# A change to a kernel

A Trainium2 kernel in raw Bass. Each change is traced through the code before it is run; then its result is given, and at the end why.

## The inputs

From the reference program:

~~~python
kernel_name = 'mk_flamingo_gated_d1_seqx_r4_717db2'
~~~

The reference program's inputs, by name, type and shape:

~~~text
x: float32 [4, 1024, 256]
ctx_1024: float32 [4, 64, 256]
g_xattn: float32 [1]
g_ffn: float32 [1]
L0_xattn_w_qs: float32 [16, 256, 64]
L0_xattn_w_ks: float32 [16, 256, 64]
L0_xattn_w_vs: float32 [16, 256, 64]
L0_xattn_w_proj: float32 [256, 1024]
L0_xattn_b_proj: float32 [256]
L0_ffn_gate_w: float32 [8, 256]
L0_ffn_w1: float32 [8, 256, 1024]
L0_ffn_w2: float32 [8, 1024, 256]
~~~

## The kernel

This version passes the check below. Parts that the changes do not touch are left out, as marked.

~~~python
from contextlib import ExitStack
import numpy as np
import concourse.bass as bass
from concourse import mybir
F32 = mybir.dt.float32
F16 = mybir.dt.float16
U32 = mybir.dt.uint32
I32 = mybir.dt.int32
ACT = mybir.ActivationFunctionType
ALU = mybir.AluOpType
AX = mybir.AxisListType
P = 128
# ... lines 13 to 18 left out
TG = 4
# ... lines 20 to 27 left out
ROW = D + 2
# ... lines 29 to 44 left out
def after(eng, sem, count):
    if isinstance(count, int) and count <= 0:
        return
    eng.wait_ge(sem, count)
def build(nc, x, ctxt, g_xattn, g_ffn, wq, wk, wv, wproj, bproj, gate, w1, w2, out):
# ... lines 50 to 55 left out
    with ExitStack() as keep:
# ... lines 57 to 71 left out
        carry.rec = carried("rec_odd", [P, 2, TG, ROW], F32)
        carry.slot = carried("slot_odd", [P, 2, TG], U32)
# ... lines 74 to 90 left out
        carry.before = carried("before", [P, P], F16)
# ... lines 92 to 172 left out
def place_rows(nc, dve, job_ps, r, s, carry, g):
    dve.wait_ge(s.pos_mm, g + 1)
    after(dve, s.pos_read, g)
# ... lines 176 to 184 left out
def record_weights(nc, dve, r, s, carry, g, rec):
    dve.wait_ge(s.lean_done, g + 1)
    nc.vector.tensor_scalar(rec[:, 0, :, D + 1], r.lean[:, :], carry.halves[:, 0:1], carry.halves[:, 0:1], ALU.mult, ALU.add)
    nc.vector.tensor_scalar(rec[:, 1, :, D + 1], r.lean[:, :], carry.halves[:, 1:2], carry.halves[:, 0:1], ALU.mult, ALU.add)
    nc.vector.tensor_copy(rec[:, :, :, D].bitcast(U32), carry.tok_ids[:, :].unsqueeze(1).broadcast_to([P, 2, TG]))
def row_numbers(nc, dve, r, s, carry, g, slot):
    dve.wait_ge(s.route_ops, g * ROUTE + 6)
    with nc.allow_low_precision(reason="one term of each sum is not zero: a row number, exact in float32"):
        nc.vector.tensor_reduce(slot[:, :, :], r.mask[:, :, :, :], AX.X, ALU.add)
    nc.vector.tensor_scalar(carry.tok_ids[:, :], carry.tok_ids[:, :], float(G), None, ALU.add).then_inc(s.slots_done, 1)
def attention(nc, ctx, dram, carry, weights):
    ident = carry.ident
    gate_t, ones, before, iota_e, tok_ids, minus_half = (
        carry.gate_t, carry.ones, carry.before, carry.iota_e, carry.tok_ids, carry.minus_half)
# ... lines 199 to 238 left out
    rec = [sb("rec_even", [P, 2, TG, ROW], F32), carry.rec]
    slot = [sb("slot_even", [P, 2, TG], U32), carry.slot]
# ... lines 241 to 267 left out
    records_in = [sem(f"records_in{i}") for i in range(2)]
# ... lines 269 to 317 left out
    def _(sp):
# ... lines 319 to 329 left out
        def load_w1(e):
            after(sp, split_lo, WC * e - WC // 2)
            sp.dma_start(stage[:, 0:WN // 2].rearrange("p (k f) -> p k f", k=KD),
                         at(dram["w1"], e, "o d f -> (o d) f").rearrange("(k p) f -> p k f", p=P)).then_inc(stage_in[0], 16)
        def load_w2(e):
            after(sp, split_lo, WC * e)
# ... lines 336 to 354 left out
        def load_first_blocks(blocks):
            if blocks[0] == 0:
                sp.wait_ge(table_ops, 12)
                sp.wait_ge(records_in[0], 16 + 32 * TG * (B - 1))
                sp.wait_ge(records_in[1], 16 + 32 * TG * (B - 2))
# ... lines 360 to 402 left out
    def _(pe):
# ... lines 404 to 429 left out
        def project_v(part):
            c, h = part // 2, part % 2
            pe.wait_ge(wv_in, 16)
            after(pe, v_placed, part - 1)
# ... lines 434 to 438 left out
        def project_q(g, p, par):
            n = pair_no(g, p)
            after(pe, q_sb, n)
# ... lines 442 to 459 left out
        def scores(b, n, p):
# ... lines 461 to 463 left out
            after(pe, s_sub, n)
# ... lines 465 to 470 left out
        def transpose_probs(n, p):
            pe.wait_ge(p_nrm, n + 1)
            after(pe, e_sb, n)
# ... lines 474 to 478 left out
        def probs_v(b, n, p):
# ... lines 480 to 486 left out
            after(pe, r_mul, n)
# ... lines 488 to 491 left out
        def project_out(g, n, p):
# ... lines 493 to 498 left out
            if p == 0:
                after(pe, x1_done, g)
# ... lines 501 to 514 left out
        def x2_transpose(g, par, k):
            pe.wait_ge(ln2_done, g + 1)
            for t in range(TG):
                last = nc.tensor.transpose(job_ps[:, t * P:(t + 1) * P], rec[par][:, 0, t, k * P:(k + 1) * P], ident[:, :])
# ... lines 519 to 587 left out
    def _(act):
# ... lines 589 to 592 left out
        def ln1_apply(g, par, tiles=range(TG)):
            if tiles[0] == 0:
                act.wait_ge(ln1_shift, g)
                after(act, xt_tp, 2 * g)
# ... lines 597 to 629 left out
        def copy_q(n, p):
# ... lines 631 to 635 left out
            after(act, r_mul, n - NP + 1)
            nc.scalar.mul(q32[:, p, :], q_ps[:, :], 1.0 / WS).then_inc(q_sb, 1)
        def probs_out(n, p):
            act.wait_ge(pt_mm, n + 1)
            after(act, ot_mm, n - 1)
            nc.scalar.copy(e32[:, p % 2, :], pt_ps[:, :]).then_inc(e_sb, 1)
        def exps(n, p):
            act.wait_ge(s_sub, n + 1)
            after(act, p_nrm, n - 1)
            nc.scalar.activation(ex[:, p % 2].rearrange("p t m -> p (t m)"),
                                 ssub[:, p % 2].rearrange("p t h m -> p (t h m)"), ACT.Exp).then_inc(e_x, 1)
        def product_hi(n, p):
            act.wait_ge(r_mul, n + 1)
            after(act, pj_mm, n - 1)
            nc.scalar.copy(r_h[:, p % 2, :], r32[:, p % 2, :]).then_inc(r_hi, 1)
        def x2_copy(g, k):
            act.wait_ge(x2_tp, 2 * g + k + 1)
            if k == 0:
                after(act, routed.lg_mm, g)
# ... lines 655 to 658 left out
        def ln2_apply(g, par, scattered, tiles=range(TG)):
            if tiles[0] == 0:
                act.wait_ge(ln2_shift, g + 1)
                after(act, records_in[par], scattered)
            for t in tiles:
                last = nc.scalar.activation(by_block(rec[par][:, 0, t, 0:D]), xres[par][:, t, :].rearrange("p (k a j) -> p k a j", k=KD, j=SQ), ACT.Identity,
# ... lines 665 to 667 left out
        def second_record(g, par):
            act.wait_ge(ln2_done, g + 1)
            nc.scalar.copy(rec[par][:, 1, :, 0:D], rec[par][:, 0, :, 0:D]).then_inc(rec_done, 1)
# ... lines 671 to 742 left out
    def _(dve):
# ... lines 744 to 750 left out
        def ln1_moments(g):
            dve.wait_ge(ln1_ops, 3 * g + 1)
            after(dve, xn_done, g)
# ... lines 754 to 801 left out
        def score_sub(n, p):
            dve.wait_ge(s_max, n + 1)
            after(dve, e_x, n - 1)
            nc.vector.tensor_tensor(ssub[:, p % 2], s_ps[:, :, :, :],
                                    smax[:, p % 2].unsqueeze(3).broadcast_to([P, TG, 2, M]), ALU.subtract).then_inc(s_sub, 1)
        def exp_sum(n, p):
# ... lines 808 to 810 left out
            after(dve, p_nrm, n - 1)
            nc.vector.reciprocal(rinv[:, p % 2], esum[:, p % 2]).then_inc(e_inv, 1)
        def times_q(n, p):
            dve.wait_ge(ot_mm, n + 1)
            dve.wait_ge(q_sb, n + 1)
            after(dve, r_lo, min(n - 1, NS - 2) if isinstance(n, int) else n - 1)
# ... lines 817 to 845 left out
        def early_table(i):
            first_past = past[:, 0:FIRST, :]
            after(dve, table_ops, i - 1)
# ... lines 849 to 895 left out
        def between(g, k, p, gap):
# ... lines 897 to 923 left out
            if p == 5:
                if gap == 1:
                    count_rows(nc, dve, job_ps, routed, carry, g - 2)
                if gap == 2:
                    record_weights(nc, dve, route, routed, carry, g - 2, rec[k])
                if gap == 3:
                    pick_rows(nc, dve, route, routed, g - 2)
                if gap == 4:
                    row_numbers(nc, dve, route, routed, carry, g - 2, slot[k])
# ... lines 933 to 1023 left out
    def _(pool):
# ... lines 1025 to 1055 left out
        def normalize(n, p):
            pool.wait_ge(e_inv, n + 1)
            after(pool, pt_mm, n - 1)
# ... lines 1059 to 1063 left out
        def scatter(g, par, i):
            if i == 0:
                pool.wait_ge(routed.slots_done, g + 1)
                pool.wait_ge(rec_done, g + 1)
                nc.gpsimd.tensor_tensor(wait_mark[:, 1:2], wait_mark[:, 0:1], wait_mark[:, 0:1], ALU.add)
            c, t = i // TG, i % TG
            pool.indirect_dma_start(records, bass.IndirectOffsetOnAxis(slot[par][:, c, t:t + 1], 0),
                                    rec[par][:, c, t, :], None).then_inc(records_in[par], 16)
        def step(g, k, p, pairs_back=LAST):
# ... lines 1073 to 1079 left out
            if p >= 5 and known(g, 2):
                scatter(g - 2, k, p - 5)
            if p < 5 and known(g, 3):
                scatter(g - 3, 1 - k, p + 3)
            if pairs_back >= 5:
                product_lo(n - 5, (p - 5) % NP)
        for g in range(GB + 1):
            for p in range(NP):
                step(g, g % 2, p, pairs_back=min(LAST, g * NP + p))
                if g == 0 and p == 2:
                    pool.wait_ge(consts_set, CONSTS)
                    pool.indirect_dma_start(dram["out"], bass.IndirectOffsetOnAxis(pad_rec[:, D:D + 1].bitcast(U32), 0), pad_rec[:, 0:D],
                                            None).then_inc(records_in[0], 16)
                    pool.indirect_dma_start(records, bass.IndirectOffsetOnAxis(spare_slot[:, :], 0), pad_rec[:, :],
                                            None).then_inc(records_in[1], 16)
# ... lines 1095 to 1103 left out
        pool.wait_ge(records_in[0], 16 + 32 * TG * (B - 1))
        pool.wait_ge(records_in[1], 16 + 32 * TG * (B - 2) + 16 * (2 * TG - LEFT))
def experts(nc, ctx, dram, carry, loads_base, weights):
# ... lines 1107 to 1127 left out
    rec = [sb("last_rec", [P, 2, TG, ROW], F32), carry.rec]
    slot = [sb("last_slot", [P, 2, TG], U32), carry.slot]
# ... lines 1130 to 1143 left out
    x1_stored, carried_in, records_in, pads_in = (sem(f"last_{n}") for n in ("x1_stored", "carried_in", "records_in", "pads_in"))
    TABLE = 19
    loads = sem("weight_loads")
    meta_done, w1_ready, h_mm, h_act, h_hi, h_lo, y_mm, y_out, added = (sem(n) for n in (
        "meta_done", "w1_ready", "h_mm", "h_act", "h_hi", "h_lo", "y_mm", "y_out", "added"))
# ... lines 1149 to 1179 left out
    def _(sp):
# ... lines 1181 to 1195 left out
        sp.wait_ge(records_in, 2 * 2 * TG * 16)
        sp.wait_ge(added, 16 * NB)
    @block.tensor
    def _(pe):
        def hidden(i, r):
            pe.wait_ge(x_lo, i + 1)
            after(pe, h_act, i - 1)
# ... lines 1203 to 1210 left out
        def down(i, r, e):
            pe.wait_ge(h_lo, i + 1)
            after(pe, y_out, i - 1)
# ... lines 1214 to 1224 left out
        def routing(j, i):
            if i in (2, 3):
                k = i - 2
                if k == 0:
                    pe.wait_ge(ln2_done, j + 1)
                    after(pe, routed.pos_read, j)
                else:
                    pe.wait_ge(x2_copied, 2 * j + 1)
                for t in range(TG):
                    last = nc.tensor.transpose(job_ps[:, t * P:(t + 1) * P], rec[j][:, 0, t, k * P:(k + 1) * P], ident[:, :])
# ... lines 1235 to 1248 left out
    def _(act):
# ... lines 1250 to 1255 left out
        def x_high(i, r):
            act.wait_ge(x_turned, i + 1)
            after(act, h_mm, i - 1)
            nc.scalar.copy(xt_h[:, r % 2], xt[:, :, :]).then_inc(x_hi, 1)
        def silu(i, r):
            act.wait_ge(h_mm, i + 1)
            after(act, h_lo, i - 1)
            nc.scalar.activation(hid[:, r % 2], h_ps[r % 2][:, :, :], ACT.Silu, scale=1.0 / WS).then_inc(h_act, 1)
        def weigh(i, r):
            act.wait_ge(y_mm, i + 1)
            act.wait_ge(meta_done, i + 1)
            after(act, added, (i - 1) * 16)
# ... lines 1268 to 1276 left out
        def routing(j, i):
            if i == 1:
# ... lines 1279 to 1281 left out
                for t in range(TG):
                    last = nc.scalar.activation(by_block(rec[j][:, 0, t, 0:D]), carry.x1[j][:, t, :].rearrange("p (k a j) -> p k a j", k=KD, j=SQ), ACT.Identity,
                                                bias=shift[:, j, t:t + 1], scale=rstd[:, j, t:t + 1])
                last.then_inc(ln2_done, 1)
            if i in (2, 3):
                act.wait_ge(x2_tp, KD * j + i - 1)
                if i == 2:
                    after(act, routed.lg_mm, j)
                nc.scalar.copy(x2t[:, i - 2, :], job_ps[:, :]).then_inc(x2_copied, 1)
            if i == 4:
                nc.scalar.copy(rec[j][:, 1, :, 0:D], rec[j][:, 0, :, 0:D]).then_inc(rec_done, 1)
# ... lines 1293 to 1295 left out
        def everything_there():
            act.wait_ge(table_ops, TABLE)
            act.wait_ge(carried_in, 16 * LEFT)
            act.wait_ge(records_in, 2 * 2 * TG * 16)
# ... lines 1300 to 1303 left out
    def _(dve):
        def turn_x(i, r):
            dve.wait_ge(rows_in[r], block_loads(i, r))
            after(dve, x_hi, i)
            after(dve, x_lo, i)
            turn_rows(nc, xt, rows, r).then_inc(x_turned, 1)
        def copy_meta(i, r):
            dve.wait_ge(rows_in[r], block_loads(i, r))
            after(dve, added, (i - RB + 1) * 16)
            nc.vector.tensor_copy(meta[:, r, :], meta_in[:, r, :]).then_inc(meta_done, 1)
        def x_low(i, r):
            dve.wait_ge(x_hi, i + 1)
            after(dve, h_mm, i - 1)
            nc.vector.tensor_tensor(xt_l[:, r % 2], xt[:, :, :], xt_h[:, r % 2], ALU.subtract).then_inc(x_lo, 1)
        def take_w1(i, r, e):
            dve.wait_ge(loads, e * (16 * LOADS) + 1)
            after(dve, h_mm, i - 1)
            nc.vector.tensor_copy(w1_now[:, r % 2], weights[:, bass.ds(e, 1), :, 0:KD * F].rearrange("p o s n -> p (o s) n")).then_inc(w1_ready, 1)
        def split_h(i, r):
            dve.wait_ge(h_act, i + 1)
            after(dve, y_mm, i - 1)
# ... lines 1325 to 1362 left out
        def late_table(i):
            dve.wait_ge(table_ops, i - 1)
            if i == 2:
                op = nc.vector.tensor_tensor(under[:, :, :], carry.steps_128[:, :, :], count1[:, :].unsqueeze(2).broadcast_to([1, E, T // P]), ALU.is_lt)
            if i == 3:
                op = nc.vector.tensor_reduce(blocks[:, :], under[:, :, :], AX.X, ALU.add)
            if i == 4:
                op = nc.vector.tensor_tensor(taken[:, :], carry.full[:, :], carry.full_ends[:, :], ALU.subtract)
            if i == 5:
                op = nc.vector.tensor_scalar(taken[:, :], taken[:, :], float(SAFE), 0.0, ALU.add, ALU.max)
            if i == 6:
                op = nc.vector.tensor_tensor(taken[:, :], taken[:, :], carry.full[:, :], ALU.min)
            if i == 7:
                op = nc.vector.tensor_tensor(left[:, :], blocks[:, :], taken[:, :], ALU.subtract)
            if i == 8:
                op = nc.vector.tensor_tensor(cum[:, :, :], carry.upto[:, :, :], left[:, :].unsqueeze(1).broadcast_to([1, E, E]), ALU.mult)
            if i == 9:
                op = nc.vector.tensor_reduce(ends[:, :], cum[:, :, :], AX.X, ALU.add)
            if i == 10:
                op = nc.vector.tensor_copy(jump[:, :], blocks[:, :])
            if i == 11:
                op = nc.vector.tensor_tensor(jump[:, 0:E - 1], blocks[:, 0:E - 1], taken[:, 1:E], ALU.subtract)
            if i == 12:
                op = nc.vector.tensor_tensor(past[:, :, :], carry.block_no[:, 0:LATE, :], ends[:, :].unsqueeze(1).broadcast_to([1, LATE, E]), ALU.is_ge)
            if i == 13:
                op = nc.vector.tensor_reduce(blk_e[:, :], past[:, :, :], AX.X, ALU.add)
            if i == 14:
                op = nc.vector.tensor_tensor(past[:, :, :], past[:, :, :], jump[:, :].unsqueeze(1).broadcast_to([1, LATE, E]), ALU.mult)
            if i == 15:
                op = nc.vector.tensor_reduce(blk_s[:, :], past[:, :, :], AX.X, ALU.add)
            if i == 16:
                op = nc.vector.scalar_tensor_tensor(blk_s[:, :], carry.block_no[:, 0:LATE, 0], taken[:, 0:1], blk_s[:, :], ALU.add, ALU.subtract)
            if i == 17:
                op = nc.vector.tensor_scalar(blk_s[:, :], blk_s[:, :], float(P), None, ALU.mult)
            if i == 18:
                op = nc.vector.scalar_tensor_tensor(blk_s[:, :], blk_e[:, :], float(REGION), blk_s[:, :], ALU.mult, ALU.add)
            if i == 19:
                nc.vector.tensor_scalar(table[:, NB + SAFE:2 * NB], blk_s[:, :], float(E * REGION), None, ALU.min)
                op = nc.vector.tensor_scalar(table[:, SAFE:NB], blk_e[:, :], float(E - 1), None, ALU.min)
            op.then_inc(table_ops, 1)
        def between(i, gap):
            if not isinstance(i, int):
                return
            for j in range(2):
                choose_at = 6 + j * BEHIND
                if i == choose_at:
                    if gap == 0:
                        turn_logits(nc, dve, job_ps, route, routed, j)
                    if gap == 1:
                        best_logits(nc, dve, route, routed, j)
                    if gap == 2:
                        best_experts(nc, dve, route, routed, j)
                    if gap == 3:
                        choice_masks(nc, dve, route, routed, carry, j)
                if i == choose_at + 1 and gap == 0:
                    both_masks(nc, dve, route, routed, j)
                if i == choose_at + 2:
                    if gap == 0:
                        place_rows(nc, dve, job_ps, route, routed, carry, j)
                    if gap == 1:
                        if j == 1:
                            dve.wait_ge(carried_in, 16 * LEFT)
                        record_weights(nc, dve, route, routed, carry, j, rec[j])
                    if gap == 2:
                        count_rows(nc, dve, job_ps, routed, carry, j)
                        pick_rows(nc, dve, route, routed, j)
                    if gap == 3:
                        if j == 1:
                            dve.wait_ge(routed.pos_read, 2)
                            nc.vector.tensor_tensor(count1[:, :], carry.next_row[0:1, :], carry.region_start[:, :], ALU.subtract).then_inc(table_ops, 1)
                            nc.vector.tensor_copy(pad_first[:, :], carry.next_row[0:1, :]).then_inc(pad_slots, 1)
                        row_numbers(nc, dve, route, routed, carry, j, slot[j])
            if LATE_AT <= i < LATE_AT + 4:
                op = 2 + 5 * (i - LATE_AT) + gap
                if op <= TABLE:
                    late_table(op)
        def everything_there():
            dve.wait_ge(table_ops, TABLE)
        run(dve, step, routing, everything_there)
    @block.gpsimd
    def _(pool):
        def step(i, r):
            pool.wait_ge(y_out, i + 1)
            after(pool, added, i * 16)
            pool.indirect_dma_start(out, bass.IndirectOffsetOnAxis(meta[:, r, 0:1].bitcast(U32), 0), y[:, r % 2, :], None,
                                    compute_op=ALU.add).then_inc(added, 16)
        def scatter(records_of, slots_of, n, landed):
            c, t = n // TG, n % TG
            pool.indirect_dma_start(records, bass.IndirectOffsetOnAxis(slots_of[:, c, t:t + 1], 0), records_of[:, c, t, :],
                                    None).then_inc(landed, 16)
        def ln2_rstd_of(j):
            pool.wait_ge(ln2_ops, 3 * j + 3)
            nc.gpsimd.tensor_tensor(rstd[:, j, :], vare[:, j, :], carry.minus_half[:, :], ALU.pow).then_inc(ln2_rstd, 1)
        def routing(j, i):
            if i == -1:
                ln2_rstd_of(j)
            if i in (6, 7, 8, 9):
                if i == 6:
                    pool.wait_ge(routed.slots_done, j + 1)
                    pool.wait_ge(rec_done, j + 1)
                for n in range(2 * (i - 6), 2 * (i - 5)):
                    scatter(rec[j], slot[j], n, records_in)
        def everything_there():
            pool.wait_ge(x1_stored, 16)
        for n in range(2 * TG - LEFT, 2 * TG):
            scatter(carry.rec, carry.slot, n, carried_in)
        for i in range(NB):
            step(i, i % RB)
            if i < HEAD:
                for j in range(2):
                    routing(j, i - 1 - j * BEHIND)
            if i == HEAD - 1:
                everything_there()
def kernel(x, ctx_1024, g_xattn, g_ffn, L0_xattn_w_qs, L0_xattn_w_ks, L0_xattn_w_vs, L0_xattn_w_proj, L0_xattn_b_proj,
           L0_ffn_gate_w, L0_ffn_w1, L0_ffn_w2):
    import concourse.bacc as bacc
    from concourse.bass_utils import run_bass_kernel_spmd
    nc = bacc.Bacc("TRN2", target_bir_lowering=False, num_devices=1)
    wq = np.asarray(L0_xattn_w_qs).reshape(2, H // 2, P, KD, DK).transpose(0, 2, 3, 1, 4).reshape(2, P, KD, H // 2 * DK)
    wk = np.asarray(L0_xattn_w_ks).reshape(H, P, KD, DK).transpose(1, 2, 0, 3).reshape(P, KD, H * DK)
    wv = np.asarray(L0_xattn_w_vs).reshape(NP, 2, P, KD, DK).transpose(2, 3, 1, 0, 4).reshape(P, KD, 2, NP * DK)
    wproj = np.asarray(L0_xattn_w_proj).reshape(D, NP, P).transpose(2, 1, 0)
    ctxt = np.asarray(ctx_1024).reshape(B // 2, 2, M, P, KD)[:, (0, 1, 0)].transpose(3, 4, 0, 1, 2)
    gate = np.asarray(L0_ffn_gate_w).reshape(E, KD, P // SQ, SQ).transpose(0, 2, 1, 3).reshape(E, KD, P).transpose(2, 1, 0)
    given = dict(x=x, ctxt=ctxt, g_xattn=g_xattn, g_ffn=g_ffn, wq=wq, wk=wk, wv=wv,
                 wproj=wproj, bproj=L0_xattn_b_proj, gate=gate, w1=L0_ffn_w1, w2=L0_ffn_w2)
    arrays = {f"in_{n}": np.ascontiguousarray(a) for n, a in given.items()}
    inputs = {n: nc.dram_tensor(f"in_{n}", given[n].shape, F32, kind="ExternalInput").ap() for n in given}
    out = nc.dram_tensor("out", (T + P, D), F32, kind="ExternalOutput").ap()
    build(nc, out=out, **inputs)
    got = run_bass_kernel_spmd(nc, [arrays], core_ids=[0])
    return got.results[0]["out"][0:T].reshape(B, L, D)
~~~

## The check

Each version is built for the chip and then run in the instruction-level simulator with its race detector on. The run must end, and the outputs must be finite and agree with the reference within bounds. A version can fail by a data race, a semaphore race, a deadlock, NaN or inf, wrong values, a read of memory that it has not written, or a refusal by the build. The simulator fills memory that was never written with NaN and refuses most reads of bytes that still belong to an earlier tile.

## Change 1, to the kernel above

~~~diff
--- before.py
+++ after.py
@@ -1443,7 +1443,7 @@
     def _(pool):
         def step(i, r):
             pool.wait_ge(y_out, i + 1)
-            after(pool, added, i * 16)
+            after(pool, added, (i - 1) * 16)
             pool.indirect_dma_start(out, bass.IndirectOffsetOnAxis(meta[:, r, 0:1].bitcast(U32), 0), y[:, r % 2, :], None,
                                     compute_op=ALU.add).then_inc(added, 16)
         def scatter(records_of, slots_of, n, landed):
~~~

### Trace

1. Inventory. There is one hunk, in `experts`, GpSimd block, `step(i, r)`: `after(pool, added, i * 16)` becomes `after(pool, added, (i - 1) * 16)`. It touches semaphore `added`, the accumulating indirect DMA into DRAM `out`, its source `y[:, r % 2, :]`, and its index column `meta[:, r, 0:1]`. No shape, operand or allocation changes.

2. Who uses `added`. The only printed increment is `.then_inc(added, 16)` in `step`, one per block. Printed waits are: `step` itself; `weigh` on ScalarE, `after(act, added, (i - 1) * 16)`; `copy_meta` on VectorE, `after(dve, added, (i - RB + 1) * 16)`; and SP's `sp.wait_ge(added, 16 * NB)`.

3. Before the change, by hand. Step 0 has no wait. Step 1 waits for 16, and only DMA 0 has been issued. Step 2 waits for 32, with DMAs 0 and 1 issued. Each wait equals the total issued so far, so one accumulate is in flight at a time and 16·i has a single meaning.

4. After the change, by hand. Step 0 waits for -16, and `after` returns on `count <= 0`. Step 1 waits for 0 and also returns, so DMA 1 is issued once `y_out` reaches 2, with nothing requiring DMA 0 to have landed. Step 2 waits for 16 while DMAs 0 and 1 (32 in total) are outstanding. A middle trip, i = 10, waits for 144 of 160 issued, with DMAs 8 and 9 possibly both open. The last, NB-1, waits for 16·(NB-2) of 16·(NB-1).

5. Does `y_out` restore the order? `pool.wait_ge(y_out, i + 1)` needs `weigh(1)` for step 1, and `weigh(1)` waits on `added` for 0, which is no wait. For i = 2, `weigh(2)` waits for 16, and DMA 1 may be in flight by then, since only `y_out` 2 gated it. `y_out` therefore does not order DMA 0 before DMA 1.

6. Does the queue order them? Both go out on the GpSimd queue. The Trainium skill, on DMA, says that DMAs through the same engine are not ordered, that nothing orders DMAs across the 16 engines, and that two DMAs in flight on one semaphore let a wait be met by the later DMA's early completions. So the 16 that step 2 waits for can be made of DMA 1's increments, or of a mix. `weigh(2)` has the same ambiguity: 16 is meant to say that DMA 0 has finished reading `y[:, 0, :]`, yet DMA 1 can supply it.

7. Consequence for `y`. `weigh(2)` overwrites the slot DMA 0 reads, guarded only by that ambiguous 16. It is a second symptom of the same cause.

8. Consequence for `out`. DMAs 0 and 1 are both `compute_op=ALU.add` into `out`. The skill's DMA rules say that an accumulate holds nothing between read and write, so overlapping rows lose additions. Do blocks 0 and 1 share rows? The late table computes `blk_e` by counting ends passed, which runs in expert order; if the early one does the same, adjacent first blocks could belong to one expert and hold distinct tokens. The early table lines and SAFE are left out, so this is unsettled. Two records per token and padded blocks make sharing likely later on. The passing code also keeps several scatters into `records` open at once, so unordered indirect writes to one tensor are not flagged merely for sharing the tensor.

9. `meta` reuse. `copy_meta(i)` waits for 16·(i-RB+1). Formerly DMA i-RB was complete by count. Now the count can include a later DMA's increments where two are open; RB is left out, so the margin is unknown. SP's final wait for 16·NB is the full total and stays sound.

10. Does anything deadlock? The wait is weaker than before, so each increment still arrives. No hang follows.

11. Weighing. From i = 2 on, two unordered increments of `added` can each meet one wait, on both GpSimd and ScalarE, whatever the routing data. That is certain on structure. An overlap in `out` between DMAs 0 and 1 would be met a step earlier, but depends on their row indices. A simulator that completes one queue's DMAs in order could let it through. The forecast is a semaphore race on `added`, with a data race on `out` or `y` as the close second.

Verdict before the run: it fails with a semaphore race (chance of passing: 10 in 100).

### Result

The version failed with a semaphore race.

~~~text
SemaphoreRace: Activation (I-13413) waits for semaphore $221 added >= 16, which can be met by Pool (I-16260) (incremented it to 16) and also by Pool (I-16266) (incremented it to 32): on hardware the wait may pass after either.
~~~

## Trying a fix

Steps 4 and 6 found it: `weigh(2)` on Activation waits `added >= 16`, which Pool's accumulate 0 or unordered accumulate 1 can meet. Repair: separate counts and, because blocks may share `out` rows (step 8), disjoint columns in flight. Two serial half-row streams supply both; parity semaphores supply only the first.

~~~diff
--- before.py
+++ after.py
@@ -1145,4 +1145,6 @@
     TABLE = 19
     loads = sem("weight_loads")
+    half_added = sem("half_added")
+    half_rows = sb("half_rows", [P, RB, 2], U32)
     meta_done, w1_ready, h_mm, h_act, h_hi, h_lo, y_mm, y_out, added = (sem(n) for n in (
         "meta_done", "w1_ready", "h_mm", "h_act", "h_hi", "h_lo", "y_mm", "y_out", "added"))
@@ -1195,4 +1197,5 @@
         sp.wait_ge(carried_in, 16 * LEFT)
         sp.wait_ge(records_in, 2 * 2 * TG * 16)
+        sp.wait_ge(half_added, 16 * NB)
         sp.wait_ge(added, 16 * NB)
     @block.tensor
@@ -1265,4 +1268,5 @@
             act.wait_ge(y_mm, i + 1)
             act.wait_ge(meta_done, i + 1)
+            after(act, half_added, (i - 1) * 16)
             after(act, added, (i - 1) * 16)
             nc.scalar.mul(y[:, r % 2, :], y_ps[r % 2], meta[:, r, 1:2]).then_inc(y_out, 1)
@@ -1310,5 +1314,8 @@
         def copy_meta(i, r):
             dve.wait_ge(rows_in[r], block_loads(i, r))
+            after(dve, half_added, (i - RB + 1) * 16)
             after(dve, added, (i - RB + 1) * 16)
+            nc.vector.tensor_scalar(half_rows[:, r, 0:1], meta_in[:, r, 0:1].bitcast(U32), 2.0, None, ALU.mult)
+            nc.vector.tensor_scalar(half_rows[:, r, 1:2], meta_in[:, r, 0:1].bitcast(U32), 2.0, 1.0, ALU.mult, ALU.add)
             nc.vector.tensor_copy(meta[:, r, :], meta_in[:, r, :]).then_inc(meta_done, 1)
         def x_low(i, r):
@@ -1444,6 +1451,10 @@
         def step(i, r):
             pool.wait_ge(y_out, i + 1)
-            after(pool, added, (i - 1) * 16)
-            pool.indirect_dma_start(out, bass.IndirectOffsetOnAxis(meta[:, r, 0:1].bitcast(U32), 0), y[:, r % 2, :], None,
+            out_halves = out.rearrange("t (h d) -> (t h) d", h=2)
+            after(pool, half_added, i * 16)
+            pool.indirect_dma_start(out_halves, bass.IndirectOffsetOnAxis(half_rows[:, r, 0:1], 0), y[:, r % 2, 0:D // 2], None,
+                                    compute_op=ALU.add).then_inc(half_added, 16)
+            after(pool, added, i * 16)
+            pool.indirect_dma_start(out_halves, bass.IndirectOffsetOnAxis(half_rows[:, r, 1:2], 0), y[:, r % 2, D // 2:D], None,
                                     compute_op=ALU.add).then_inc(added, 16)
         def scatter(records_of, slots_of, n, landed):
~~~

Each half waits for every earlier accumulate of its columns, so each count has one meaning, and the first half of a block may still start before the previous block's second half has landed. `weigh`, `copy_meta` and SP wait for both counts. Risks are the `rearrange` of `out`, whose local form is left out, one more semaphore, the new tile's space, and left-out users of `added`. These make a pass likely but not certain. Chance of passing: 66 in 100.

The patched version passed the check.

The run confirms that the build takes the `rearrange` of `out`, the new tile and the semaphore, and that values and ordering pass in the simulator, not on a chip. The patch cures the fault. It gives up part of the overlap: only a block's first half may run beside the previous block's second half. The try guessed at left-out lines for the local form of `out`. No hunk was tested alone.

## Why change 1 failed

A wait for a count is sound when an increment that it does not count is ordered after the wait, or after the increments that it does count. Before the change, Pool's `after(pool, added, i * 16)` gave that order: the count equalled all that had been issued, so no later accumulate could start before the earlier ones had landed. After the change, accumulate 1 is ordered neither after accumulate 0 nor after the wait of `weigh(2)` for 16.

A chip would be exposed too. The Trainium skill's page on DMA says that two in-flight DMAs on one semaphore let a count pass before the earlier one has landed. `weigh(2)` may then rewrite the slot `y[:, r % 2, :]` while block 0's DMA still reads it; the context lines of the patch print that write, `nc.scalar.mul(y[:, r % 2, :], y_ps[r % 2], meta[:, r, 1:2]).then_inc(y_out, 1)`. The page also says that overlapping accumulates lose additions where rows of `out` coincide. No chip run shows either.

The trace in hindsight. The forecast was right. Step 6 decided it, by naming both the shared-semaphore rule and the exact wait, `weigh(2)` for 16 with DMAs 0 and 1 outstanding. The counts of step 4 hold. Step 5's link from `y_out` to `weigh(1)` and step 7's write of `y` rested on a line that the kernel above leaves out; the context of the patch prints it and bears both out. Step 8's "make sharing likely later on" is a guess that the results do not settle, and the margin that step 9 leaves open stays open. No run reported a data race on `out` or `y`. The patched version excludes both by order: each half of the columns is accumulated serially, and `weigh` waits for both halves.

To carry over. When a wait in front of an operation that increments a semaphore is loosened, check every wait on that semaphore, on the same engine and on the others: a wait is sound when each increment that it does not count is ordered after that wait, or after the increments that it counts.
